# A change to a kernel

A Trainium2 kernel in raw Bass. Each change is traced through the code before it is run; then its result is given, and at the end why.

## The inputs

From the reference program:

~~~python
kernel_name = 'mk_xattn_ffn_d1_seqx_r4_ad2f57'
~~~

The reference program's inputs, by name, type and shape:

~~~text
x: float32 [4, 512, 512]
ctx_2048: float32 [4, 512, 512]
L0_xattn_Wq: float32 [512, 512]
L0_xattn_bq: float32 [512]
L0_xattn_Wkv: float32 [512, 1024]
L0_xattn_bkv: float32 [1024]
L0_xattn_Wp: float32 [512, 512]
L0_xattn_bp: float32 [512]
L0_ffn_router_w: float32 [32, 512]
L0_ffn_expert_bias: float32 [32]
L0_ffn_gate_w: float32 [32, 256, 512]
L0_ffn_up_w: float32 [32, 256, 512]
L0_ffn_down_w: float32 [32, 512, 256]
L0_ffn_shared_gate_w: float32 [256, 512]
L0_ffn_shared_up_w: float32 [256, 512]
L0_ffn_shared_down_w: float32 [512, 256]
~~~

## The kernel

This version passes the check below. Parts that the changes do not touch are left out, as marked.

~~~python
import math
from contextlib import ExitStack
import concourse.bass as bass
from concourse import mybir
F32 = mybir.dt.float32
BF16 = mybir.dt.bfloat16
I32 = mybir.dt.int32
U32 = mybir.dt.uint32
I8 = mybir.dt.int8
U8 = mybir.dt.uint8
U16 = mybir.dt.uint16
ACT = mybir.ActivationFunctionType
ALU = mybir.AluOpType
AX = mybir.AxisListType
P = 128
ROUND = 1.5 * 2.0 ** 23
def attention_and_experts(nc, x, ctx_in, wq, wkv, wp, biases, bv, router, ebias, moe_w, out):
    T, D = x.shape
    TK = ctx_in.shape[0]
    DC = D // P
    HD = 32
    H = D // HD
    TT = T // P
    KT = TK // P
    GK = KT // DC
    E = router.shape[1] // DC
    I = D // 2
    TOP = 4
    EW = moe_w.shape[2]
    HALF = TK // 2
    LAG = 6
    BEHIND = 2
    OUT_AT = (9, 11, 13, 14)
# ... lines 34 to 40 stand in the diff
    LATE = TT - EARLY
    QSCALE = 1.0 / math.sqrt(HD)
    LN255 = math.log(255.0)
    EPS = 1e-5
    PAIR = 2 * H
    acc_dram = nc.dram_tensor("acc_dram", (T + P, D), F32, kind="Internal").ap()
    xn2_dram = nc.dram_tensor("xn2_dram", (T, D + E), F32, kind="Internal").ap()
    with ExitStack() as es:
        def sb(name, shape, dt):
            return es.enter_context(nc.sbuf_tensor(name, shape, dt))
        psS = [es.enter_context(nc.psum_tensor(f"psS{c}", [P, HALF], F32)) for c in range(2)]
        psAV = [es.enter_context(nc.psum_tensor(f"psAV{c}", [P, D], F32)) for c in range(2)]
        psT = es.enter_context(nc.psum_tensor("psT", [P, D], F32))
        psP = es.enter_context(nc.psum_tensor("psP", [P, D], F32))
        psO = psAV[1]
        ident = sb("ident", [P, P], F32)
        identb = sb("identb", [P, P], BF16)
        ones3 = sb("ones3", [3, P], BF16)
        bias3 = sb("bias3", [3, 3 * D], BF16)
        logits = sb("logits", [P, TT, E], F32)
        neghalf = sb("neghalf", [P, 1], F32)
        upper = sb("upper", [P, P], BF16)
        onesb = sb("onesb", [P, P], BF16)
        ebias_sb = sb("ebias_sb", [P, E], F32)
        count = sb("count", [P, P], F32)
        count_i = sb("count_i", [P, P], I32)
        part = sb("part", [P, 2], F32)
        part_i = sb("part_i", [P, 2], I32)
        ln255 = sb("ln255", [P, 1], F32)
        WORDS = 50900
        mem = sb("mem", [P, WORDS], F32)
        at = [0]
        def cut(words, dt=F32):
            a = mem[:, at[0]:at[0] + words]
            at[0] += words
            assert at[0] <= WORDS, at[0]
            return a if dt == F32 else a.bitcast(dt)
# ... lines 78 to 93 left out
        bst = [cut(6) for _ in range(2)]
        mv = [cut(2) for _ in range(2)]
        ve = [cut(1) for _ in range(2)]
        rstd = [cut(1) for _ in range(2)]
        shift = [cut(4)[:, 0:1] for _ in range(2)]
        amax, rc, rz = cut(H), cut(H), cut(H)
        sq = [cut(H) for _ in range(2)]
        nsq = [cut(H) for _ in range(2)]
        Z = [cut(H) for _ in range(2)]
# ... lines 103 to 105 left out
        ct = [cut(D) for _ in range(4)]
# ... lines 107 to 114 left out
        ks = [cut(D) for _ in range(2)]
        kr = cut(D)
        kamax, ksc, krc = cut(H), cut(H), cut(H)
        kst = [cut(H * P // 2, BF16).rearrange("p (h j d) -> p h j d", h=H, j=4) for _ in range(2)]
        wkv_start = at[0]
        wkv_sb = cut(DC * 2 * D).rearrange("p (c n) -> p c n", c=DC)
        at[0] = phase_start
        S = [cut(TK) for _ in range(NS)]
        p8 = [cut(TK // 4, U8) for _ in range(NS)]
        pT = [cut(TK // 4, U16) for _ in range(NS)]
        pb = [cut(TK // 2, BF16).rearrange("p (j b q) -> p j b q", b=2, q=P) for _ in range(NS)]
        an = cut(D)
        anT = cut(D).rearrange("p (c t) -> p c t", c=DC)
        x1 = cut(D)
        xn2 = cut(D)
        assert at[0] >= wkv_start
        qT = [cut(H * P // 2, BF16).rearrange("p (h q) -> p h q", h=H) for _ in range(2)]
        xn2T = cut(D).rearrange("p (c t) -> p c t", c=DC)
        at[0] = 0
        absl, ex, u, lnu, inv, score, sel, full, prod, share = (
            cut(TT * E).rearrange("p (t e) -> p t e", t=TT) for _ in range(10))
        onehot = [cut(TT * E).rearrange("p (t e) -> p t e", t=TT) for _ in range(TOP)]
        maskb = cut(TT * E // 2, BF16)
        top8 = cut(TT * 8).rearrange("p (t k) -> p t k", t=TT)
        top8i = cut(TT * 8, U32).rearrange("p (t k) -> p t k", t=TT)
        topf = cut(TT * TOP).rearrange("p (t k) -> p t k", t=TT)
        slotf, slot_n, slot_i = (cut(TOP * TT).rearrange("p (k t) -> p k t", k=TOP) for _ in range(3))
        share_sum = cut(TT)
        tiles_of, ends, base, ones_e = cut(E), cut(E), cut(E), cut(E)
        ends_i = cut(E, I32)
        extraf = cut(1)
        extra_sb = cut(1, I32)
        ends_col = cut(1)
# ... lines 148 to 169 stand in the diff
                     for i in range(2)]
        lists = lists[:, 2 * place_words:]
        tile_hot = [lists[:, i * hot_words:(i + 1) * hot_words].bitcast(BF16).rearrange("p (t n) -> p t n", t=TT)
                    for i in range(2)]
        lists = lists[:, 2 * hot_words:]
        named = [lists[:, 2 * i * hot_words:2 * (i + 1) * hot_words].bitcast(BF16).rearrange(
            "p (t w n) -> p t w n", t=TT, w=2) for i in range(2)]
        assert 2 * place_words + 6 * hot_words <= (RING - FREE_RING) * EW
        bankK = (psP[:], psAV[1][:], psAV[0][:], psS[0][:, D:2 * D])
        bankT = psT[:]
        bankH = psP[:, 0:I]
        bankG = (psS[0][:, 0:D], psS[0][:, D:2 * D])
        bankY = (psS[1][:, 0:D], psS[1][:, D:2 * D])
        bankR = psAV[0][:]
        bankX = psAV[1][:]
        bankL = psAV[0][:, 0:2 * NT]
        def sem(name):
            return es.enter_context(nc.semaphore(name))
        attn_done = sem("attn_done")
        attn_ev = sem("attn_ev")
        attn_mm = sem("attn_mm")
        attn_tr = sem("attn_tr")
        av_done = sem("av_done")
        bias_in = sem("bias_in")
        bias_moved = sem("bias_moved")
        bias_part = sem("bias_part")
        key_bias_moved = sem("key_bias_moved")
        v_cp_dve = sem("v_cp_dve")
        bias_ready = sem("bias_ready")
        bias_split = sem("bias_split")
# ... lines 200 to 202 left out
        down_mm = sem("down_mm")
# ... lines 204 to 246 left out
        tokens_tr = sem("tokens_tr")
# ... lines 248 to 253 left out
        v_recip = sem("v_recip")
        v_scale = sem("v_scale")
        v_tr = sem("v_tr")
        v_whole = sem("v_whole")
        v_whole_act = sem("v_whole_act")
        w_k = sem("w_k")
        w_kv = sem("w_kv")
        w_p = sem("w_p")
        w_q = sem("w_q")
        wp_scaled = sem("wp_scaled")
        x1_ready = sem("x1_ready")
        x1_stored = sem("x1_stored")
        xT_ready = sem("xT_ready")
        x_again = sem("x_again")
        x_in = sem("x_in")
        xn2_ready = sem("xn2_ready")
        xn2_stored = sem("xn2_stored")
        xn_ready = sem("xn_ready")
        y_ready = sem("y_ready")
        spare_zero = sem("spare_zero")
        y_zero = sem("y_zero")
        s_top = sem("r_top")
        r_totals = sem("r_totals")
        r_ends = sem("r_ends")
        r_extra = sem("r_extra")
        list_made = sem("list_made")
        list_ready = sem("list_ready")
        listed = sem("listed")
        share_ready = sem("share_ready")
        share_stored = sem("share_stored")
# ... lines 284 to 291 stand in the diff
        own_again = sem("own_again")
        out_copied = sem("out_copied")
        context_in = [sem(f"context_in_{i}") for i in range(4)]
        half_max = [sem(f"half_max_{i}") for i in range(2)]
        keys_moved = [sem(f"keys_moved_{i}") for i in range(2)]
        ln_ag = [sem(f"ln_ag_{i}") for i in range(2)]
        ln_bn = [sem(f"ln_bn_{i}") for i in range(2)]
        ln_root = [sem(f"ln_root_{i}") for i in range(2)]
        out_stored = [sem(f"out_stored_{i}") for i in range(2)]
        expert_in = [sem(f"expert_in_{i}") for i in range(RING)]
        added = sem("added")
        own_in = [sem(f"own_in_{i}") for i in range(MU)]
        residual_in = [sem(f"residual_in_{i}") for i in range(MU)]
        probs_moved = [sem(f"probs_moved_{i}") for i in range(NS)]
        queries_moved = [sem(f"queries_moved_{i}") for i in range(2)]
        minus_ready = sem("minus_ready")
        ln255_ready = sem("ln255_ready")
        scores_made = [sem(f"scores_made_{i}") for i in range(2)]
        tokens_in = [sem(f"tokens_in_{i}") for i in range(4)]
        y_stored = [sem(f"y_stored_{i}") for i in range(2)]
        def due(value):
            return not isinstance(value, int) or value > 0
        def apart(eng, value):
            if not isinstance(value, int):
                eng.sem_inc(passed, 1)
        def there(t):
            return not isinstance(t, int) or 0 <= t < TT
        block = es.enter_context(nc.Block())
        def bc(ap, n):
# ... lines 321 to 349 left out
        def pe_finish(pe, t, stage, bank):
            if not there(t):
                return
            if stage == 0:
                pe.wait_ge(attn_done, t + 1)
                pe.wait_ge(query_ev, t + 3 if not isinstance(t, int) else min(t + 3, TT))
# ... lines 356 to 366 left out
        def pe_route(pe, t, stage):
            if not there(t):
                return
            if stage == 0:
                pe.wait_ge(xn2_ready, t + 1)
                pe.wait_ge(attn_ev, t + 2 if not isinstance(t, int) else min(t + 2, TT))
# ... lines 373 to 375 left out
            else:
                pe.wait_ge(router_ev, t + 1)
                pe.wait_ge(q8_ready, t + 4 if not isinstance(t, int) else min(t + 4, TT))
# ... lines 379 to 382 left out
        def pe_step(pe, tt, l):
# ... lines 384 to 397 left out
            if not isinstance(n, int) or 0 <= n - LAG < TT * H:
# ... lines 399 to 448 left out
        def dve_mean(dve, k, t):
            dve.wait_ge(ln_bn[k], t + 1)
            apart(dve, t + 1)
            if due(3 * t):
                dve.wait_ge(ln_root[k], 3 * t)
                apart(dve, t + 1)
# ... lines 455 to 460 left out
        def dve_scale(dve, t, p):
# ... lines 462 to 466 left out
            nc.vector.tensor_scalar(sq[p], amax, QSCALE / 127.0, 1e-8, ALU.mult, ALU.max).then_inc(q_scale, 1)
# ... lines 468 to 470 left out
            nc.vector.tensor_scalar(rz2, rc, QSCALE, None, ALU.mult).then_inc(q_factor, 1)
        def dve_whole(dve, t):
# ... lines 473 to 477 left out
            nc.vector.tensor_tensor(hv(q8), hv(psP[:]), bc(rz2, HD), ALU.mult).then_inc(q8_ready, 1)
        rz2 = sb("rz2", [P, H], F32)[:]
        def dve_step(dve, tt, l):
# ... lines 481 to 483 left out
            if there(t):
# ... lines 485 to 487 left out
                nc.vector.tensor_scalar(S[slot][:, 0:HALF], psS[0][:], 1.0, None, ALU.mult, ALU.max,
                                            accum_out=M[:, 2 * slot:2 * slot + 1]).then_inc(half_max[0], 1)
            if h == LAG + 1 and there(t - 1):
# ... lines 491 to 497 left out
                nc.vector.tensor_tensor(hv(an), hv(psAV[1 - p][:]), bc(rz, HD), ALU.mult).then_inc(attn_done, 1)
            if h == 15 and there(t - 1):
# ... lines 500 to 507 left out
                nc.vector.tensor_tensor(x1, psAV[1 - p][:], xr, ALU.add).then_inc(x1_ready, 1)
# ... lines 509 to 514 left out
            if there(t):
                dve.wait_ge(scores_made[1], n + 1)
                dve.wait_ge(half_max[0], n + 1)
                nc.vector.tensor_scalar(S[slot][:, HALF:TK], psS[1][:], 1.0, M[:, 2 * slot:2 * slot + 1],
                                            ALU.mult, ALU.max, accum_out=M[:, 2 * slot + 1:2 * slot + 2]).then_inc(half_max[1], 1)
            if h == 13 and there(t - 2):
                if due(t - 1):
                    dve.wait_ge(router_mm, t - 1)
                nc.vector.tensor_copy(logits[:, t - 2, :] if isinstance(t, int)
                                          else logits[:, bass.ds(t - 2, 1), :].rearrange("p a e -> p (a e)"),
# ... lines 525 to 533 left out
        def pool_root(pool, k, t):
            pool.wait_ge(ln_ag[k], t + 1)
            apart(pool, t + 1)
            nc.gpsimd.tensor_scalar(ve[k], mv[k][:, 1:2], EPS, 1.0, ALU.add, ALU.mult).then_inc(ln_root[k], 1)
            pool.wait_ge(ln_root[k], 3 * t + 1)
            apart(pool, t + 1)
            nc.gpsimd.tensor_tensor(rstd[k], ve[k], neghalf[:], ALU.pow).then_inc(ln_root[k], 1)
            pool.wait_ge(ln_root[k], 3 * t + 2)
            apart(pool, t + 1)
            nc.gpsimd.tensor_scalar(shift[k], mv[k][:, 0:1], rstd[k], -1.0, ALU.mult, ALU.mult).then_inc(ln_root[k], 1)
        def pool_normal(pool, t):
            pool.wait_ge(ln_root[0], 3 * t + 3)
            apart(pool, t + 1)
            if due(t):
                pool.wait_ge(query_tr, t)
                apart(pool, t)
            nc.gpsimd.tensor_scalar(xn, xt, rstd[0], shift[0], ALU.mult, ALU.add).then_inc(xn_ready, 1)
        def pool_spread(pool, t, p):
            pool.wait_ge(q8_ready, t + 1)
            apart(pool, t + 1)
            nc.gpsimd.tensor_scalar(nsq[p], sq[p], -1.0, 1.0, ALU.mult, ALU.mult).then_inc(minus_ready, 1)
            nc.gpsimd.tensor_scalar(qst, hv(q8).unsqueeze(2).to_broadcast([P, H, 4, HD]),
                                        1.0, 0.0, ALU.mult, ALU.add).then_inc(q_spread, 1)
        def pool_step(pool, tt, l):
            n, p, h = PAIR * tt + l, l // H, l % H
            t = 2 * tt + p
            if not isinstance(n, int) or 0 <= n - BEHIND < TT * H:
# ... lines 561 to 564 left out
                apart(pool, 16 * (use + 1))
                if due(m - NS + 1):
                    pool.wait_ge(av_done, m - NS + 1)
                    apart(pool, m - NS + 1)
                nc.gpsimd.tensor_scalar(
                    pb[slot], pT[slot].bitcast(U8).rearrange("p (j q b) -> p j b q", b=2, q=P),
                    1.0, 0.0, ALU.mult, ALU.add).then_inc(probs_ready, 1)
            if h == 1 and there(t - 2):
                pool_root(pool, 1, t - 2)
            if h == 2 and there(t - 2):
                if isinstance(t, int):
                    pool.wait_ge(ln_root[1], 3 * (t - 2) + 3)
                else:
                    pool.wait_ge(ln_root[1], 3 * t - 3)
                    apart(pool, t)
                if due(t - 2):
                    pool.wait_ge(xn2_stored, 16 * (t - 2))
                    apart(pool, t)
                    pool.wait_ge(router_tr, t - 2)
                    apart(pool, t)
                nc.gpsimd.tensor_scalar(xn2, x1, rstd[1], shift[1], ALU.mult, ALU.add).then_inc(xn2_ready, 1)
            if h == 9 and there(t + 1):
                pool.wait_ge(queries_moved[p], 16 * (tt + 1))
                apart(pool, 16 * (tt + 1))
# ... lines 589 to 593 left out
        def rows(ap, t):
            return ap[t * P:(t + 1) * P, :] if isinstance(t, int) else ap[bass.ds(t * P, P), :]
        def sp_step(sp, tt, l):
            n, p, h = PAIR * tt + l, l // H, l % H
            t = 2 * tt + p
            if h == 2 and there(t + 2):
                sp.wait_ge(xn_ready, t + 2)
                apart(sp, t + 2)
                sp.dma_start(xt, rows(x, t + 2)).then_inc(x_in, 16)
            if h == 2 and there(t - 1):
                if due(t - 1):
                    sp.wait_ge(x1_ready, t - 1)
                    apart(sp, t - 1)
                sp.dma_start(xr, rows(x, t - 1)).then_inc(x_again, 16)
            if h == 5 and there(t - 2):
                if due(t - 1):
                    sp.wait_ge(xn2_ready, t - 1)
                    apart(sp, t - 1)
                sp.dma_start(rows(xn2_dram, t - 2)[:, 0:D], xn2).then_inc(xn2_stored, 16)
            if there(t):
                slot, use = l % NS, (PAIR // NS) * tt + l // NS
                sp.wait_ge(exp_done, n + 1)
                apart(sp, n + 1)
                if due(n - NS + 1):
                    sp.wait_ge(probs_ready, n - NS + 1)
                    apart(sp, n - NS + 1)
                sp.dma_start_transpose(pT[slot].rearrange("p (j q) -> p j q", q=P),
                                           p8[slot].bitcast(U16)).then_inc(probs_moved[slot], 16)
            if h == 11 and there(t + 1):
                sp.wait_ge(q_spread, t + 2)
                apart(sp, t + 2)
                if due(H * t):
                    sp.wait_ge(scores_made[1], H * t)
                    apart(sp, H * t)
                sp.dma_start_transpose(qT[1 - p], qst.rearrange("p h j d -> p (h j d)")).then_inc(queries_moved[1 - p], 16)
            if h == 15 and there(t - 1):
                if due(t):
                    sp.wait_ge(x1_ready, t)
                    apart(sp, t)
                sp.dma_start(rows(acc_dram, t - 1), x1).then_inc(x1_stored, 16)
# ... lines 634 to 643 left out
        def pool_constants(pool):
# ... lines 645 to 650 left out
            nc.gpsimd.iota(part_i[:, 1:2], pattern=[[0, 1]], base=T, channel_multiplier=1).then_inc(r_iota, 1)
            pool.wait_ge(r_iota, 5)
            nc.gpsimd.tensor_copy(count[:], count_i[:]).then_inc(r_iota, 1)
            nc.gpsimd.tensor_copy(part[:], part_i[:]).then_inc(r_iota, 1)
        def pool_lists(pool):
            pool.wait_ge(r_iota, 7)
            blocks = count[:, 0:TT].unsqueeze(2).to_broadcast([P, TT, NT])
            for j in range(TOP):
# ... lines 659 to 661 left out
                nc.gpsimd.tensor_scalar(named[j % 2][:, :, 0, :], tile_hot[j % 2], part[:, 0:1], 1.0,
                                            ALU.mult, ALU.mult).then_inc(list_ready, 1)
                nc.gpsimd.tensor_tensor(named[j % 2][:, :, 1, :], tile_hot[j % 2], blocks, ALU.mult).then_inc(list_ready, 1)
        def pe_tokens(pe, k, l):
            pe.wait_ge(own_in[l], 16 * (k // MU + 1))
            if due(k):
                pe.wait_ge(xT_ready, k)
            for c in range(DC):
                last = nc.tensor.transpose(bankT[:, c * P:(c + 1) * P], xg[l][:, c * P:(c + 1) * P], ident[:])
            last.then_inc(tokens_tr, 1)
# ... lines 672 to 678 left out
        def pe_up(pe, k, o, w, seen=None, xo=None):
            pe.wait_ge(xT_ready, (k if seen is None else seen) + 1)
            if due(k - 1):
                pe.wait_ge(gu_ready, k - 1)
            for c in range(DC):
                last = nc.tensor.matmul(bankG[o], xT[o if xo is None else xo][:, c, :], w(c * 2 * I, 2 * I), start=(c == 0), stop=(c == DC - 1))
            last.then_inc(gu_mm, 1)
        def pe_down(pe, k, o, w):
            pe.wait_ge(hT_ready, k + 1)
            if due(k - 1):
                pe.wait_ge(y_ready, k - 1)
            for c in range(I // P):
                last = nc.tensor.matmul(bankY[o], hT[o][:, c, :], w(DC * 2 * I + c * D, D),
                                        start=(c == 0), stop=(c == I // P - 1))
            last.then_inc(down_mm, 1)
        def act_tokens(act, k, o):
            act.wait_ge(tokens_tr, k + 1)
# ... lines 696 to 698 left out
        def act_hidden(act, k, o):
            act.wait_ge(h_tr, k + 1)
            if due(k - 1):
                act.wait_ge(down_mm, k - 1)
# ... lines 703 to 713 left out
        def dve_hid(dve, k, o):
# ... lines 715 to 717 left out
            nc.vector.tensor_tensor(hid[o], sg[o], gu[o][:, I:2 * I], ALU.mult).then_inc(h_ready, 1)
        def shared_weights(at0, n):
            return shared_w[:, at0:at0 + n]
        def pe_early(pe):
# ... lines 722 to 725 left out
            for k in range(EARLY):
                o, before_o = k % 2, (k - 1) % 2
                if k + 1 < EARLY:
                    pe_tokens(pe, k + 1, (k + 1) % MU)
# ... lines 730 to 742 left out
            pe_hidden(pe, EARLY - 1, (EARLY - 1) % 2)
            pe_down(pe, EARLY - 1, (EARLY - 1) % 2, shared_weights)
# ... lines 745 to 759 left out
        def pe_experts(pe):
            pe.wait_ge(r_ends, 2)
            nc.tensor.matmul(bankX[:, E + P:E + P + NT], onesb[0:E, :], passed_hot[0:E, :],
                             start=True, stop=True).then_inc(r_totals, 1)
        def pe_list(pe, j):
            pe.wait_ge(list_made, 2 * j + 2)
            pe.wait_ge(list_ready, 2 * j + 2)
            for t in range(TT):
                last = nc.tensor.matmul(bankL[:, 0:2 * NT], place_hot[j % 2][:, t, :],
# ... lines 769 to 771 left out
        def act_early(act):
# ... lines 773 to 784 left out
            for k in range(EARLY):
                if k + 1 < EARLY:
# ... lines 787 to 790 left out
            act_hidden(act, EARLY - 1, (EARLY - 1) % 2)
        def dve_early(dve):
# ... lines 793 to 803 left out
            def early_out(k):
                o = k % 2
                dve.wait_ge(down_mm, k + 1)
                if k >= 2:
                    dve.wait_ge(y_stored[o], 16 * (k // 2))
                dve.wait_ge(residual_in[k % MU], 16 * (k // MU + 1))
                nc.vector.tensor_tensor(y[o], bankY[o], x1g[k % MU], ALU.add).then_inc(y_ready, 1)
# ... lines 811 to 817 left out
            v_.tensor_scalar(u, ex, 1.0, None, ALU.add).then_inc(r_plus, 1)
            dve.wait_ge(r_plus, 1)
            then(v_.tensor_scalar(full, u, -1.0, None, ALU.add))
# ... lines 821 to 823 left out
            then(v_.tensor_tensor(prod, prod, inv, ALU.mult))
            then(v_.tensor_tensor(prod, prod, lnu, ALU.add))
            v_.tensor_tensor(full, sel, prod, ALU.add).then_inc(r_soft, 1)
# ... lines 827 to 829 left out
            then(v_.tensor_tensor(sel, score, ebias_sb[:].unsqueeze(1).to_broadcast([P, TT, E]), ALU.add))
# ... lines 831 to 843 left out
            then(v_.tensor_tensor(full, onehot[0], onehot[1], ALU.add))
# ... lines 845 to 847 left out
            then(v_.tensor_tensor(full, full, onehot[2], ALU.add))
            then(v_.tensor_tensor(onehot[3], grid, topf[:, :, 3:4].to_broadcast([P, TT, E]), ALU.is_equal))
            hidden(2)
            then(v_.tensor_tensor(full, full, onehot[3], ALU.add))
# ... lines 852 to 854 left out
            then(v_.tensor_tensor(prod, score, full, ALU.mult))
            then(v_.tensor_reduce(share_sum, prod, AX.X, ALU.add))
            hidden(3)
            then(v_.tensor_scalar(share_sum, share_sum, 1e-20, None, ALU.add))
            then(v_.reciprocal(share_sum, share_sum))
            v_.tensor_tensor(share, prod, share_sum.unsqueeze(2).to_broadcast([P, TT, E]), ALU.mult).then_inc(share_ready, 1)
# ... lines 861 to 863 left out
            then(v_.tensor_scalar(tiles_of, bankX[:, 0:E], 1.0 / P, (P - 1.0) / P - 0.5 + 0.5 / P, ALU.mult, ALU.add))
            then(v_.tensor_scalar(tiles_of, tiles_of, ROUND, ROUND, ALU.add, ALU.subtract))
            v_.tensor_tensor_scan(ends, ones_e, tiles_of, 0.0, ALU.mult, ALU.add).then_inc(r_ends, 1)
            dve.wait_ge(r_ends, 1)
            then(v_.tensor_tensor(base, ends, tiles_of, ALU.subtract))
            then(v_.tensor_scalar(base, base, float(P), None, ALU.mult))
            gate(4)
            then(v_.tensor_tensor(sel, bankR.rearrange("p (t e) -> p t e", t=TT),
                                  base.unsqueeze(1).to_broadcast([P, TT, E]), ALU.add))
            then(v_.tensor_tensor(prod, onehot[0], sel, ALU.mult))
            hidden(4)
            then(v_.tensor_reduce(slotf[:, 0, :], prod, AX.X, ALU.add))
            then(v_.tensor_tensor(prod, onehot[1], sel, ALU.mult))
            then(v_.tensor_reduce(slotf[:, 1, :], prod, AX.X, ALU.add))
            early_out(3)
            gate(5)
            then(v_.tensor_tensor(prod, onehot[2], sel, ALU.mult))
            then(v_.tensor_reduce(slotf[:, 2, :], prod, AX.X, ALU.add))
            hidden(5)
            then(v_.tensor_tensor(prod, onehot[3], sel, ALU.mult))
            then(v_.tensor_reduce(slotf[:, 3, :], prod, AX.X, ALU.add))
            then(v_.tensor_scalar(slot_n, slotf, 1.0 / P, -0.5 + 0.5 / P, ALU.mult, ALU.add))
            then(v_.tensor_scalar(slot_n, slot_n, ROUND, ROUND, ALU.add, ALU.subtract))
            then(v_.scalar_tensor_tensor(slot_i, slot_n, -float(P), slotf, ALU.mult, ALU.add))
            tiles = count[:, 0:NT].unsqueeze(1).to_broadcast([P, TT, NT])
            places = count[:].unsqueeze(1).to_broadcast([P, TT, P])
            def tile_of(j):
                if j >= 2:
                    dve.wait_ge(list_ready, 2 * j - 2)
                v_.tensor_tensor(tile_hot[j % 2], tiles, slot_n[:, j, :].unsqueeze(2).to_broadcast([P, TT, NT]),
# ... lines 894 to 904 left out
            tile_of(1)
            early_out(5)
            gate(7)
            place_of(1)
            hidden(7)
            dve.wait_ge(r_totals, 2)
            then(v_.tensor_copy(ends_col[0:E, :], bankX[0:E, E:E + 1]))
            v_.tensor_scalar(passed_hot[0:E, :], count[0:E, 0:NT], ends_col[0:E, :], None, ALU.is_ge).then_inc(r_ends, 1)
            early_out(6)
            gate(8)
            tile_of(2)
            hidden(8)
            early_out(7)
            place_of(2)
            gate(9)
            tile_of(3)
            hidden(9)
            early_out(8)
            place_of(3)
            gate(10)
            then(v_.tensor_scalar(extraf, ends[:, E - 1:E], 0.5, -SURE / 2.0 + 0.25, ALU.mult, ALU.add))
            then(v_.tensor_scalar(extraf, extraf, ROUND, ROUND, ALU.add, ALU.subtract))
            hidden(10)
            then(v_.tensor_scalar(extraf, extraf, 0.0, None, ALU.max))
            v_.tensor_copy(extra_sb, extraf).then_inc(r_extra, 1)
            v_.tensor_copy(ends_i, ends).then_inc(r_extra, 1)
            early_out(9)
            gate(11)
            hidden(11)
# ... lines 934 to 943 stand in the diff
            early_out(11)
        def sp_early(sp):
            sp.wait_ge(av_done, TT * H)
            sp.wait_ge(router_mm, TT)
            sp.wait_ge(logits_cp, TT)
            def tokens(k):
                sp.dma_start(xg[k % MU][:, 0:D], rows(xn2_dram, k)[:, 0:D]).then_inc(own_in[k % MU], 16)
            def residual(k):
                sp.dma_start(x1g[k % MU], rows(acc_dram, k)).then_inc(residual_in[k % MU], 16)
            tokens(0)
            sp.dma_start(shared_w, moe_w[E, :, :]).then_inc(shared_in, 16)
            for k in range(1, MU):
                tokens(k)
            for k in range(MU):
                residual(k)
            for k in range(EARLY):
                if k < FREE_RING:
                    sp.dma_start(ring[:, k * EW:(k + 1) * EW], moe_w[k, :, :]).then_inc(expert_in[k], 16)
                sp.wait_ge(y_ready, k + 1)
                sp.dma_start(rows(acc_dram, k), y[k % 2]).then_inc(y_stored[k % 2], 16)
                if k + MU < EARLY:
                    sp.wait_ge(tokens_tr, k + 1)
                    tokens(k + MU)
                    residual(k + MU)
                if k == 3:
                    sp.wait_ge(share_ready, 1)
                    sp.dma_start(xn2_dram[:, D:D + E].rearrange("(t p) e -> p t e", p=P), share).then_inc(share_stored, 16)
            for m in range(LATE):
                sp.dma_start(xs[m], rows(xn2_dram, EARLY + m)[:, 0:D]).then_inc(late_in, 16)
        def sp_experts(sp):
            sp.wait_ge(listed, TOP)
            for s in range(FREE_RING, RING):
                sp.dma_start(ring[:, s * EW:(s + 1) * EW], moe_w[s, :, :]).then_inc(expert_in[s], 16)
            for s in range(RING):
                sp.wait_ge(expert_in[s], 16)
                sp.sem_inc(expert_there, 1)
            sp.wait_ge(r_extra, 2)
            for e in range(RING, E):
                s = e % RING
                done = sp.value_load(ends_i[0:1, e - RING:e - RING + 1], min_val=0, max_val=RT) + EARLY
                sp.wait_ge(down_mm, done)
                apart(sp, done)
                sp.dma_start(ring[:, s * EW:(s + 1) * EW], moe_w[e, :, :]).then_inc(expert_in[s], 16)
                if e > RING:
                    sp.wait_ge(expert_in[(e - 1) % RING], 16 * ((e - 1) // RING + 1))
                    sp.sem_inc(expert_there, 1)
            sp.wait_ge(expert_in[(E - 1) % RING], 16 * ((E - 1) // RING + 1))
            sp.sem_inc(expert_there, 1)
        def sp_late(sp):
            extra = sp.value_load(extra_sb[0:1, 0:1], min_val=0, max_val=E // 2)
            end = extra * 2 + (EARLY + SURE)
            sp.wait_ge(added, 16 * (extra * 2 + SURE))
            apart(sp, end)
            for m in range(LATE):
# ... lines 998 to 1006 stand in the diff
        FIRST = EARLY // MU
        GROUPS = SURE // MU
        def column(ap, k):
            return ap[:, k:k + 1] if isinstance(k, int) else ap[:, bass.ds(k, 1)]
        def later(kk, l):
            return not isinstance(kk, int) or MU * kk + l > EARLY
        def routed(eng, step, tail):
            eng.wait_ge(r_extra, 2)
            extra = eng.value_load(extra_sb[0:1, 0:1], min_val=0, max_val=E // 2)
            for l in range(MU):
                step(eng, FIRST, l)
            with eng.Fori(FIRST + 1, FIRST + GROUPS) as kk:
                for l in range(MU):
                    step(eng, kk, l)
            with eng.Fori(FIRST + GROUPS, FIRST + GROUPS + E // MU) as kk:
                for half in range(2):
                    with eng.If(2 * kk + half < extra + 2 * (FIRST + GROUPS)):
# ... lines 1024 to 1059 stand in the diff
            for l in range(MU):
                pool.wait_ge(tokens_in[l], 16 * ((end - EARLY + 5 + MU - 1 - l) // MU))
                apart(pool, end)
# ... lines 1063 to 1071 stand in the diff
        def expert_of(eng, k):
            return eng.value_load(column(te_sb[0:1, :], k - EARLY), min_val=0, max_val=E - 1)
        def weights_of(e):
            return lambda at0, n: ring[:, bass.ds((e % RING) * EW + at0, n)]
        def pe_gathered(pe, kk, l):
            pe.wait_ge(tokens_in[l], 16 * (kk - FIRST + 1))
            pe.wait_ge(xT_ready, MU * kk + l)
            for c in range(DC):
                last = nc.tensor.transpose(bankT[:, c * P:(c + 1) * P], xg[l][:, c * P:(c + 1) * P], ident[:])
            last.then_inc(tokens_tr, 1)
        def pe_routed(pe, kk, l):
            k, o, b = MU * kk + l, l % 2, (l - 1) % 2
            if not later(kk, l):
                pe.wait_ge(te_ready, 1)
            e = expert_of(pe, k)
            if later(kk, l):
                w_before = weights_of(expert_of(pe, k - 1))
            else:
                pe_gathered(pe, kk, l)
            pe_gathered(pe, kk + (l + 1) // MU, (l + 1) % MU)
            if later(kk, l):
                pe_hidden(pe, k - 1, b)
            pe.wait_ge(expert_there, e + 1)
            pe_up(pe, k, o, weights_of(e))
            if later(kk, l):
                pe_down(pe, k - 1, b, w_before)
        def pe_late(pe, end):
            def late_tokens(m):
                if m == 0:
                    pe.wait_ge(late_in, 16 * LATE)
                pe.wait_ge(xT_ready, end + 1 + m)
                for c in range(DC):
                    last = nc.tensor.transpose(bankT[:, c * P:(c + 1) * P], xs[m][:, c * P:(c + 1) * P], ident[:])
                last.then_inc(tokens_tr, 1)
            last_weights = weights_of(expert_of(pe, end - 1))
            late_tokens(0)
            for m in range(LATE):
                if m + 1 < LATE:
                    late_tokens(m + 1)
                pe_hidden(pe, end + (m - 1), (m + 1) % 2)
                pe_up(pe, end + m, m % 2, shared_weights, end + (m + 1), (m + 1) % 2)
                if m == 0:
                    pe_down(pe, end - 1, 1, last_weights)
                else:
                    pe_down(pe, end + (m - 1), (m + 1) % 2, shared_weights)
            pe_hidden(pe, end + (LATE - 1), (LATE - 1) % 2)
            pe_down(pe, end + (LATE - 1), (LATE - 1) % 2, shared_weights)
        def act_routed(act, kk, l):
            k, o, b = MU * kk + l, l % 2, (l - 1) % 2
            if not later(kk, l):
                act_tokens(act, k, o)
            act_tokens(act, k + 1, b)
            if later(kk, l):
                act_hidden(act, k - 1, b)
            act_silu(act, k, o)
        def act_late(act, end):
            def late_tokens(m):
                act.wait_ge(tokens_tr, end + (m + 2))
                act.wait_ge(gu_mm, end + (m - 1))
                nc.scalar.activation(xT[(m + 1) % 2].rearrange("p c t -> p (c t)"), bankT, ACT.Copy).then_inc(xT_ready, 1)
            late_tokens(0)
            for m in range(LATE):
                if m + 1 < LATE:
                    late_tokens(m + 1)
# ... lines 1136 to 1148 stand in the diff
                dve.wait_ge(te_ready, 1)
            dve_gate(dve, k, o)
            e = expert_of(dve, k)
            dve.wait_ge(tokens_tr, k + 1)
# ... lines 1153 to 1180 stand in the diff
            sp.dma_start(ct[0], rows(ctx_in, 0)).then_inc(context_in[0], 16)
            wkv_chunks = wkv.rearrange("(c p) n -> p c n", p=P)
            sp.dma_start(wkv_sb[:, :, 0:D], wkv_chunks[:, :, 0:D]).then_inc(w_k, 16)
            for r in range(1, 4):
                sp.dma_start(ct[r], rows(ctx_in, r)).then_inc(context_in[r], 16)
            def move_biases(j, moved):
                for r in range(3):
                    sp.dma_start(bias3[r:r + 1, j * D:(j + 1) * D], bias_rows[:, r, j * D:(j + 1) * D]).then_inc(moved, 16)
            sp.wait_ge(bias_split, 1)
            move_biases(1, key_bias_moved)
            sp.dma_start(wkv_sb[:, :, D:2 * D], wkv_chunks[:, :, D:2 * D]).then_inc(w_kv, 16)
            sp.dma_start(bvT, bv).then_inc(w_kv, 16)
            sp.dma_start(xt, rows(x, 0)).then_inc(x_in, 16)
            sp.dma_start(wq_sb, wq.rearrange("(c p) n -> p c n", p=P)).then_inc(w_q, 16)
            sp.dma_start(wp_sb, wp.rearrange("(c p) n -> p c n", p=P)).then_inc(w_p, 16)
            sp.dma_start(router_sb, router.rearrange("p (c e) -> p c e", c=DC)).then_inc(w_p, 16)
            sp.wait_ge(bias_split, 3)
            for j in (0, 2):
                move_biases(j, bias_moved)
            sp.wait_ge(y_zero, 1)
            sp.dma_start(acc_dram[T:T + P, :], xr).then_inc(spare_zero, 16)
            sp.dma_start(ebias_sb[:], ebias.to_broadcast([P, E])).then_inc(r_bias, 16)
            def keys(g, prefetch):
                for r in range(4):
                    i = 4 * g + r
                    if prefetch:
                        sp.wait_ge(c_tr, i + 1)
                        apart(sp, i + 1)
                        nxt = ctx_in[bass.ds((i + 4) * P, P), :] if not isinstance(i, int) else rows(ctx_in, i + 4)
                        sp.dma_start(ct[r], nxt).then_inc(context_in[r], 16)
                    sp.wait_ge(k_low, i + 1)
                    apart(sp, i + 1)
                    dst = kT[:, :, bass.ds(i * P, P)] if not isinstance(i, int) else kT[:, :, i * P:(i + 1) * P]
# ... lines 1214 to 1220 left out
            sp.dma_start(xt, rows(x, 1)).then_inc(x_in, 16)
# ... lines 1222 to 1236 left out
        def _(pool):
# ... lines 1238 to 1252 left out
            for m in range(DC // 2):
                pool.wait_ge(v8_ready, m + 1)
                apart(pool, m + 1)
# ... lines 1256 to 1258 left out
                nc.gpsimd.tensor_scalar(vTb[:, m, :], vT8[:, m, :], 1.0, 0.0, ALU.mult, ALU.add).then_inc(v_whole, 1)
# ... lines 1260 to 1263 left out
            for c in range(DC):
                nc.gpsimd.tensor_scalar(wp_sb[:, c, :], wp_sb[:, c, :], sv[:, c:c + 1], 1.0, ALU.mult, ALU.mult).then_inc(wp_scaled, 1)
# ... lines 1266 to 1271 left out
        def _(act):
            def keys(g):
# ... lines 1274 to 1287 left out
                for m in range(DC):
# ... lines 1289 to 1292 left out
                    dst = vT[:, m, bass.ds(g * D, D)] if not isinstance(g, int) else vT[:, m, g * D:(g + 1) * D]
# ... lines 1294 to 1321 left out
        def _(dve):
            def keys(g):
                for r in range(4):
# ... lines 1325 to 1329 left out
                    nc.vector.tensor_scalar(ksc, kamax, 1.0 / 127.0, 1e-8, ALU.mult, ALU.max).then_inc(k_scale, 1)
# ... lines 1331 to 1333 left out
                    nc.vector.tensor_tensor(hv(k8), hv(ps), bc(krc, HD), ALU.mult).then_inc(k_whole, 1)
                    dve.wait_ge(k_whole, i + 1)
                    nc.vector.tensor_tensor(hv(ks[r % 2]), hv(k8), bc(ksc, HD), ALU.mult).then_inc(k_ready, 1)
# ... lines 1337 to 1341 left out
                for m in range(DC):
                    dve.wait_ge(v_ev, 4 * g + m + 1)
                    src = vT[:, m, bass.ds(g * D, D)] if not isinstance(g, int) else vT[:, m, g * D:(g + 1) * D]
                    if isinstance(g, int):
# ... lines 1346 to 1351 left out
                if not isinstance(g, int):
# ... lines 1353 to 1356 left out
            for j in (1, 0, 2):
                whole = bias_sb[:, j * D:(j + 1) * D]
                for r in range(3):
                    part = bias_rows[:, r, j * D:(j + 1) * D]
                    nc.vector.tensor_copy(part, whole).then_inc(bias_split if r == 2 else bias_part, 1)
                    if r < 2:
                        parts += 1
                        dve.wait_ge(bias_part, parts)
                        nc.vector.tensor_tensor(whole, whole, part, ALU.subtract).then_inc(bias_part, 1)
# ... lines 1366 to 1372 left out
            nc.vector.tensor_scalar(sv, svm, 1.0 / 127.0, 1e-8, ALU.mult, ALU.max).then_inc(v_scale, 1)
# ... lines 1374 to 1376 left out
            for m in range(DC):
                nc.vector.tensor_scalar(vT8[:, m, :], vT[:, m, :], rv[:, m:m + 1], None, ALU.mult).then_inc(v8_ready, 1)
# ... lines 1379 to 1390 left out
        def _(pe):
# ... lines 1392 to 1400 left out
            def project_keys(g, r):
# ... lines 1402 to 1408 left out
                if isinstance(i, int) and i == 0:
                    pe.wait_ge(key_bias_moved, 48)
                nc.tensor.matmul(ps, ones3[:], bias3[:, D:2 * D], start=False, stop=True).then_inc(k_mm, 1)
            def keys(g):
                transpose_context(g, 0)
                for r in range(4):
                    if r < 3:
                        transpose_context(g, r + 1)
                    if r == 0 and isinstance(g, int):
                        pe.wait_ge(w_k, 16)
                    project_keys(g, r)
                if isinstance(g, int):
# ... lines 1421 to 1460 left out
def kernel(**inputs):
# ... lines 1462 to 1466 left out
    D = x.shape[-1]
    def expert(gate, up, down):
        return np.concatenate([_chunks(np.concatenate([gate.T, up.T], axis=1)), _chunks(down.T)], axis=1)
# ... lines 1470 to 1472 left out
    arrays = {
# ... lines 1474 to 1479 left out
        "bv": bkv[D:].reshape(-1, P).T,
        "router": _chunks(a["L0_ffn_router_w"].T),
# ... lines 1482 to 1494 left out
~~~

## The check

Each version is built for the chip and then run in the instruction-level simulator with its race detector on. The run must end, and the outputs must be finite and agree with the reference within bounds. A version can fail by a data race, a semaphore race, a deadlock, NaN or inf, wrong values, a read of memory that it has not written, or a refusal by the build. The simulator fills memory that was never written with NaN and refuses most reads of bytes that still belong to an earlier tile. The race detector takes semaphore waits and drains, with what follows from them, as order. Queue order serves between TensorE's matmuls and transposes, except in the row-tile case below; on another engine it does not order a compute instruction's write after an earlier compute instruction's read, whatever the distance. It also counts as data races, when nothing orders them, two engines on one PSUM bank and 32-partition quadrant, reads included; two matmuls from different row tiles of one tiling mode into one bank and quadrant; and two Pool instructions in which different Q7 cores both read or both write the same 16 partitions, the cores being counted from each operand's start partition. A wait on an engine's compute instruction covers its earlier compute instructions. Most reads of SBUF or PSUM bytes last written under another tensor's name are refused, padding included.

## Change 1, to the kernel above

~~~diff
--- before.py
+++ after.py
@@ -34,7 +34,7 @@
     NS = 4
     SURE = T * TOP // P
     RT = SURE + E
-    NT = RT + 6
+    NT = RT + 8
     RING = 8
     FREE_RING = 5
     EARLY = 12
@@ -148,22 +148,22 @@
         passed_hot = cut(NT // 2, BF16)
         te_sb = cut(NT, I32)
         idf, pad_of, slotf_pad = cut(NT), cut(NT), cut(NT)
-        from_sb, to_sb = cut(NT, I32), cut(NT, I32)
         MU = 4
+        rows_sb = cut(NT, I32)
+        rows_by = rows_sb.rearrange("p (g l) -> p g l", l=MU)
         shared_w = cut(EW)
         ring = cut(RING * EW)
         xg = [cut(D + E) for _ in range(MU)]
         x1g = [cut(D) for _ in range(MU)]
         xs = [cut(D) for _ in range(LATE)]
-        gidx = [cut(1, I32) for _ in range(MU)]
-        sidx = [cut(1, I32) for _ in range(2)]
+        tile_rows = [cut(2, I32) for _ in range(MU)]
         kept = [cut(1) for _ in range(2)]
         xT = [cut(D).rearrange("p (c t) -> p c t", c=DC) for _ in range(2)]
         gu = [cut(2 * I) for _ in range(2)]
         sg = [cut(I) for _ in range(2)]
         hid = [cut(I) for _ in range(2)]
         hT = [cut(I).rearrange("p (c t) -> p c t", c=I // P) for _ in range(2)]
-        y = [cut(D) for _ in range(2)]
+        y = [cut(D) for _ in range(MU)]
         lists = ring[:, FREE_RING * EW:RING * EW]
         place_words, hot_words = TT * P // 2, TT * NT // 2
         place_hot = [lists[:, i * place_words:(i + 1) * place_words].bitcast(BF16).rearrange("p (t i) -> p t i", t=TT)
@@ -284,8 +284,8 @@
         share_kept = sem("share_kept")
         te_ready = sem("te_ready")
         rows_ready = sem("rows_ready")
-        gidx_ready = sem("gidx_ready")
-        sidx_ready = sem("sidx_ready")
+        tile_rows_ready = sem("tile_rows_ready")
+        out_ready = sem("out_ready")
         shared_in = sem("shared_in")
         expert_there = sem("expert_there")
         late_in = sem("late_in")
@@ -934,10 +934,9 @@
             dve.wait_ge(listed, TOP)
             then(v_.tensor_scalar(idf, bankL[:, NT:2 * NT], float(P), -1.0, ALU.mult, ALU.add))
             then(v_.tensor_tensor(idf, idf, bankL[:, 0:NT], ALU.add))
-            v_.tensor_scalar(from_sb, idf, 0.0, None, ALU.max).then_inc(rows_ready, 1)
             then(v_.tensor_scalar(pad_of, idf, 0.0, None, ALU.is_lt))
             then(v_.tensor_scalar(slotf_pad, idf, 0.0, None, ALU.max))
-            v_.scalar_tensor_tensor(to_sb, pad_of, part[:, 1:2], slotf_pad, ALU.mult, ALU.add).then_inc(rows_ready, 1)
+            v_.scalar_tensor_tensor(rows_sb, pad_of, part[:, 1:2], slotf_pad, ALU.mult, ALU.add).then_inc(rows_ready, 1)
             early_out(10)
             dve.wait_ge(r_totals, 3)
             v_.tensor_scalar(te_sb, bankX[:, E + P:E + P + NT], E - 1.0, None, ALU.min).then_inc(te_ready, 1)
@@ -998,9 +997,8 @@
                 sp.dma_start(x1g[m], rows(acc_dram, EARLY + m)).then_inc(own_again, 16)
             sp.dma_start(out[0:EARLY * P, :], acc_dram[0:EARLY * P, :]).then_inc(out_copied, 16)
             for m in range(LATE):
-                sp.wait_ge(y_ready, end + m + 1)
-                apart(sp, end)
-                sp.dma_start(rows(out, EARLY + m), y[m % 2]).then_inc(out_stored[m % 2], 16)
+                sp.wait_ge(out_ready, m + 1)
+                sp.dma_start(rows(out, EARLY + m), y[m]).then_inc(out_stored[m % 2], 16)
             sp.wait_ge(out_copied, 16)
             for o in range(2):
                 sp.wait_ge(out_stored[o], 16 * LATE // 2)
@@ -1024,36 +1022,29 @@
                         for l in (2 * half, 2 * half + 1):
                             step(eng, kk, l)
             tail(eng, extra * 2 + (EARLY + SURE))
-        def pool_gather(pool, kk, l):
+        def pool_gather(pool, l, list_column):
+            nc.gpsimd.indirect_dma_start(out=xg[l], out_offset=None, in_=xn2_dram,
+                                         in_offset=bass.IndirectOffsetOnAxis(list_column, 0),
+                                         bounds_check=T - 1, oob_is_err=False).then_inc(tokens_in[l], 16)
+        def pool_gather_next(pool, kk, l):
             k = MU * kk + l
-            pool.wait_ge(tokens_tr, k - MU + 1)
+            pool.wait_ge(tile_rows_ready, k - EARLY + 1)
             apart(pool, k)
-            if not isinstance(kk, int) or kk > FIRST:
-                pool.wait_ge(share_kept, k - MU - EARLY + 1)
-                apart(pool, k)
-            nc.gpsimd.tensor_copy(gidx[l], column(from_sb, k - EARLY)).then_inc(gidx_ready, 1)
-            pool.wait_ge(gidx_ready, k - EARLY + 1)
+            pool.wait_ge(share_kept, k - EARLY + 1)
             apart(pool, k)
-            nc.gpsimd.indirect_dma_start(out=xg[l], out_offset=None, in_=xn2_dram,
-                                         in_offset=bass.IndirectOffsetOnAxis(gidx[l], 0)).then_inc(tokens_in[l], 16)
+            pool_gather(pool, l, tile_rows[l][:, 1:2])
         def pool_step_routed(pool, kk, l):
-            k, o = MU * kk + l, l % 2
+            k = MU * kk + l
             if not later(kk, l):
-                pool_gather(pool, kk + 1, l)
-            pool_gather(pool, kk + (l + 5) // MU, (l + 1) % MU)
-            if later(kk, l - 1):
-                pool.wait_ge(added, 16 * (k - EARLY - 1))
-                apart(pool, k)
-            nc.gpsimd.tensor_copy(sidx[o], column(to_sb, k - EARLY)).then_inc(sidx_ready, 1)
-            pool.wait_ge(sidx_ready, k - EARLY + 1)
+                pool_gather_next(pool, kk, l)
+            pool_gather_next(pool, kk + (l + 1) // MU, (l + 1) % MU)
+            pool.wait_ge(y_ready, k + 1)
             apart(pool, k)
             if later(kk, l):
                 pool.wait_ge(added, 16 * (k - EARLY))
                 apart(pool, k)
-            pool.wait_ge(y_ready, k + 1)
-            apart(pool, k)
-            nc.gpsimd.indirect_dma_start(out=acc_dram, out_offset=bass.IndirectOffsetOnAxis(sidx[o], 0), in_=y[o],
-                                         in_offset=None, compute_op=ALU.add).then_inc(added, 16)
+            nc.gpsimd.indirect_dma_start(out=acc_dram, out_offset=bass.IndirectOffsetOnAxis(tile_rows[l][:, 0:1], 0),
+                                         in_=y[l], in_offset=None, compute_op=ALU.add).then_inc(added, 16)
         def pool_tail(pool, end):
             pool.wait_ge(added, 16 * (end - EARLY))
             apart(pool, end)
@@ -1063,9 +1054,9 @@
         def pool_routed(pool):
             pool.wait_ge(rows_ready, 1)
             pool.wait_ge(share_stored, 16)
+            pool.wait_ge(tokens_tr, EARLY)
             for l in range(MU):
-                pool_gather(pool, FIRST, l)
-            pool.wait_ge(rows_ready, 2)
+                pool_gather(pool, l, rows_sb[:, l:l + 1])
             for o in range(2):
                 pool.wait_ge(y_stored[o], 16 * EARLY // 2)
             routed(pool, pool_step_routed, pool_tail)
@@ -1136,13 +1127,22 @@
                 act_hidden(act, end + (m - 1), (m + 1) % 2)
                 act_silu(act, end + m, m % 2)
             act_hidden(act, end + (LATE - 1), (LATE - 1) % 2)
-        def dve_routed_out(dve, k, o):
+        def dve_routed_out(dve, k, l):
+            o = l % 2
             dve.wait_ge(down_mm, k + 1)
-            if isinstance(k, int) and k < EARLY + 2:
+            if not isinstance(k, int):
+                dve.wait_ge(added, 16 * (k - EARLY - 3))
+            elif l < 2:
                 dve.wait_ge(y_stored[o], 16 * EARLY // 2)
+            nc.vector.tensor_scalar(y[l], bankY[o], kept[o], None, ALU.mult).then_inc(y_ready, 1)
+        def dve_tile_rows(dve, kk, l):
+            k = MU * kk + l
+            if isinstance(k, int):
+                group = rows_by[:, kk - FIRST:kk - FIRST + 2, l]
             else:
-                dve.wait_ge(added, 16 * (k - EARLY - 1))
-            nc.vector.tensor_scalar(y[o], bankY[o], kept[o], None, ALU.mult).then_inc(y_ready, 1)
+                group = rows_by[:, bass.ds(kk - FIRST, 2), l]
+                dve.wait_ge(added, 16 * (k - EARLY - 3))
+            nc.vector.tensor_copy(tile_rows[l], group).then_inc(tile_rows_ready, 1)
         def dve_routed(dve, kk, l):
             k, o, b = MU * kk + l, l % 2, (l - 1) % 2
             if not later(kk, l):
@@ -1153,28 +1153,35 @@
             if later(kk, l - 1):
                 dve.wait_ge(y_ready, k - 1)
             nc.vector.tensor_copy(kept[o], xg[l][:, bass.ds(e + D, 1)]).then_inc(share_kept, 1)
+            dve_tile_rows(dve, kk, l)
             dve_hid(dve, k, o)
             if later(kk, l):
                 dve.wait_ge(share_kept, k - EARLY)
-                dve_routed_out(dve, k - 1, b)
+                dve_routed_out(dve, k - 1, (l - 1) % MU)
         def dve_late(dve, end):
             def late_out(m):
                 dve.wait_ge(down_mm, end + m + 1)
-                dve.wait_ge(own_again, 16 * LATE)
-                if m >= 2:
-                    dve.wait_ge(out_stored[m % 2], 16 * (m // 2))
-                nc.vector.tensor_tensor(y[m % 2], bankY[m % 2], x1g[m], ALU.add).then_inc(y_ready, 1)
+                dve.wait_ge(added, 16 * (end - EARLY - MU + m + 1))
+                nc.vector.tensor_scalar(y[m], bankY[m % 2], 1.0, None, ALU.mult).then_inc(y_ready, 1)
+            def late_sum(m):
+                dve.wait_ge(y_ready, end + m + 1)
+                nc.vector.tensor_tensor(y[m], y[m], x1g[m], ALU.add).then_inc(out_ready, 1)
             for m in range(LATE):
                 dve_gate(dve, end + m, m % 2)
                 dve_hid(dve, end + m, m % 2)
                 if m == 0:
                     dve.wait_ge(share_kept, end - EARLY)
-                    dve_routed_out(dve, end - 1, 1)
-                    dve.wait_ge(added, 16 * (end - EARLY - 1))
+                    dve_routed_out(dve, end - 1, MU - 1)
+                    dve.wait_ge(added, 16 * (end - EARLY - 3))
                     dve.sem_inc(share_kept, 1)
+                    dve.sem_inc(tile_rows_ready, 1)
                 else:
                     late_out(m - 1)
-            late_out(LATE - 1)
+            dve.wait_ge(own_again, 16 * LATE)
+            for m in range(LATE - 1):
+                late_sum(m)
+            dve.wait_ge(down_mm, end + LATE)
+            nc.vector.tensor_tensor(y[LATE - 1], bankY[(LATE - 1) % 2], x1g[LATE - 1], ALU.add).then_inc(out_ready, 1)
         @block.sync
         def _(sp):
             sp.dma_start(bias_sb, biases).then_inc(bias_in, 16)
~~~

### Trace

1. The diff, in order.
- NT goes from RT + 6 to RT + 8.
- from_sb/to_sb become one rows_sb with a 4-wide view rows_by. gidx/sidx become four tile_rows pairs, and y grows from 2 to MU = 4 buffers.
- Semaphores: gidx_ready and sidx_ready go; tile_rows_ready and out_ready come.
- The from_sb write goes, so rows_ready reaches 1.
- sp_late stores y[m] on out_ready.
- Pool gathers straight from rows_sb or tile_rows with a bounds check, and scatters y[l] by tile_rows[l][:, 0:1].
- pool_routed waits tokens_tr EARLY.
- DVE gains dve_tile_rows; dve_routed_out takes l; dve_late is rebuilt.

2. Shapes. PAIR = 2 * H with `h == 15`, and the psS halves `D:2 * D`, give D = 512, I = 256. `bankR.rearrange("p (t e) -> p t e", t=TT)` is 512 wide, so TT * E = 512. y[m] for m < LATE needs LATE ≤ 4 with EARLY = 12, so TT = 16, E = 32, LATE = 4. Then SURE = 64, RT = 96, NT = 104, FIRST = 3, GROUPS = 16.

3. Space and banks? NT = 104 divides by 4, giving 26 groups. EW is 3072. The cuts sum to about 48249 words against 50900, roughly 10 KiB spare. Lists take 2 * 1024 + 6 * 832 = 7040 ≤ 9216. bankL uses 208 columns and bankX ends at 32 + 128 + 104 = 264, both inside 512. Nothing overflows.

4. Index bounds? kk is at most 26, so `bass.ds(kk - FIRST, 2)` covers groups 23 and 24 of 26. Padded slots give idf = -1, hence row T + p. The gather drops it by `bounds_check=T - 1, oob_is_err=False`; the scatter writes it into the P spare rows of acc_dram. In range.

5. Is rows_sb written before DVE reads it? rows_sb precedes te_sb on DVE, and the first routed trip executes `dve.wait_ge(te_ready, 1)`, which covers earlier DVE instructions. Pool waits rows_ready 1. Both reads are ordered.

6. Skipped gather rows leave old bytes. Columns 0:D of xg[l] were filled by `tokens(k)`. Columns D:D+E come only from gathers, so a padded row of tiles 12 to 15 takes `kept` from older attention bytes in mem. Which buffer lay there depends on omitted lines. Its product goes only to spare rows, so output values do not depend on it; NaN on the way remains possible but unshown.

7. tile_rows reuse. At step k DVE writes pair l, holding tiles k and k + 4. The scatter of k - 4 is number k - 15, and the line waits `16 * (k - EARLY - 3)`, the same number. The gather that read column 1 is the one for tile k; DVE has waited `tokens_tr, k + 1`, which PE gives after tokens_in. Both old readers are done.

8. xg reuse. `pool_gather_next` waits share_kept k - 11, and DVE incremented it after tokens_tr k + 1. PE's and DVE's reads of xg[l] are therefore finished before the overwrite. The initial gathers have `pool.wait_ge(tokens_tr, EARLY)`.

9. Gather count and cycles. Four initial, one extra in the first step, then one per step: n + 5, as pool_tail's `+5` expects. Pool step k needs DVE step k + 1, which needs the scatter of k - 3 and a gather issued at pool step k - 3 for PE's next tile; both are older. The last step asks for tile_rows_ready and share_kept of end, given by the two `sem_inc` lines after scatter end - 4. No cycle appears.

10. y reuse inside the loop. y[l] at k was last read by the scatter of k - 4, number k - 15. dve_routed_out waits that. At tile 15, called with kk = 4, the value is 0, and y[3] has no earlier reader. y[0] and y[1] have `y_stored[o]` for 96. This holds in steady state.

11. The tail: is end always a multiple of 4? `end = extra * 2 + (EARLY + SURE)` = 76 + 2 * extra. The Fori's `If(2 * kk + half < extra + 2 * (FIRST + GROUPS))` admits two-step halves. For extra = 8, end = 92 and the last tile has l = 3. For extra = 7, end = 90 and the last step is 89, with l = 1. extraf is a rounding of ends * 0.5 - SURE / 2 + 0.25, so nothing forces it even.

12. Even extra, end = 92. `dve_routed_out(dve, end - 1, MU - 1)` fills y[3]; Pool's last step scatters y[3]. late_out(m) waits number end - 15 + m, exactly the scatter of end - 4 + m, the last reader of y[m]. The final y[3] write follows own_again, which SP issues after every scatter. Clean.

13. Odd extra, end = 90. DVE writes tile 89 into y[3], waiting added number 74, the scatter of tile 85. The last reader of y[3] was tile 87, number 76. Does something else order it? DVE's tokens_tr and gu_mm waits reach back to gathers issued by pool step 85, and share_kept is its own. Nothing covers scatter 87, so the write and that read are unordered.

14. It continues: Pool's step 89 has l = 1 and scatters `in_=y[l]`, y[1], which holds tile 85's result rather than tile 89's. late_out(0) waits number 75 while y[0]'s reader is tile 88, number 77; late_out(1) waits 76 while y[1]'s reader is number 78. If tile 89 is real, its sum is wrong as well.

15. Which parity occurs? With 32 experts the padding adds about 16 tiles to SURE, spread by one or two; extra = 8 covers 15 and 16, while 13, 14, 17 and 18 give 7 or 9. The printed lines do not give the counts, so parity is near even odds.

16. sp_late and the last sums: out_ready climbs to 4, with waits m + 1; late_sum waits `y_ready, end + m + 1`. PE's last pe_down needs y_ready end + 2 and late_out supplies it. These are closed.

17. Weighing: the tail assumes end ≡ 0 mod 4, while the loop lets it be 2 mod 4. With odd extra the first fault met is the unordered y[3] write against the scatter of end - 3, before any wrong sum is compared. With even extra every traced access closes. The forecast leans narrowly to a data race.

Verdict before the run: it fails with a data race (chance of passing: 45 in 100).

### Result

The version failed with a data race.

~~~text
RaceCondition: Single-core race (core 0)
WRITE(mem) without proper synchronization with prior op READ(mem) that updates added to 1216, but this WRITE only waited on added >= 1184. The prior op is SDMA packets on SWDGE queue 0 (qPoolDynamic) engines 0,1,2,3,4,5,6,7,8,9,10,11,12,13,14,15 (#156 on engine 0).
Prior Instruction I-2272 :  PL DMACopy out=[dt.float32@acc_dram_set:[[512, 2176], [1, 512]]] in=[dt.float32@mem_set+47737:[[50900, 128], [1, 512]], dt.int32@mem_set+42613:[[50900, 128], [1, 1]], R[Pool_last_index_2270]] queue=qPoolDynamic mode=Copy oob_is_err=True cce_op=AluOpType.add single_packet=False ant_dge_precooked=False  update:S[added]+=16
Current Instruction I-5474 : DVE TensorScalarPtr wait:S[added]>=R[DVE_tmp_5471] out=[dt.float32@mem_set+47737:[[50900, 128], [1, 512]]] in=[dt.float32@psS1_set+512:[[1024, 128], [1, 512]], dt.float32@mem_set+42616:[[50900, 128], [1, 1]]] op0=AluOpType.mult reverse0=False op1=AluOpType.bypass reverse1=False apply_transpose=False is_tensor_scalar_addr=False is_scalar_tensor_tensor=False is_tensor_tensor_scan=False negate_second_output=False  update:S[y_ready]++1
~~~

## Trying a fix

Step 13 found this fault. READ: `added` 1216 = 16 * 76, tile 87's scatter of y[3]. WRITE: `dve_routed_out(dve, end - 1, MU - 1)`, waiting 1184 = 16 * 74; end is 90, extra 7. Making extra even also mends steps 13 and 14's fixed buffers and counts.

~~~diff
--- before.py
+++ after.py
@@ -923,8 +923,8 @@
             place_of(3)
             gate(10)
-            then(v_.tensor_scalar(extraf, ends[:, E - 1:E], 0.5, -SURE / 2.0 + 0.25, ALU.mult, ALU.add))
+            then(v_.tensor_scalar(extraf, ends[:, E - 1:E], 0.25, -SURE / 4.0 + 0.375, ALU.mult, ALU.add))
             then(v_.tensor_scalar(extraf, extraf, ROUND, ROUND, ALU.add, ALU.subtract))
             hidden(10)
-            then(v_.tensor_scalar(extraf, extraf, 0.0, None, ALU.max))
+            then(v_.tensor_scalar(extraf, extraf, 0.0, 2.0, ALU.max, ALU.mult))
             v_.tensor_copy(extra_sb, extraf).then_inc(r_extra, 1)
             v_.tensor_copy(ends_i, ends).then_inc(r_extra, 1)
~~~

The factor rounds (ends - SURE) / 4 up, and doubling keeps extra even and at most 16. Thirteen or fourteen extra tiles now give extra 8 and end 92, where every tail buffer matches its wait. The added tiles have idf = -1, hence row T + p, so they reach only spare rows, and expert E - 1 is resident. No semaphore count or space changes. The risk is a later fault in the tail that this race hid, or stale gather columns. Chance of passing: 84 in 100.

The patched version passed the check.

The run confirms that an even `extra` clears the race; it was not run on a chip. The patch cures the fault: `end` is a multiple of 4. It gives up the two-step stop, so two padded tiles may be added. "No semaphore count or space changes" is too wide: with `end` 92, `added` reaches 16 * 80, not 16 * 78. No printed assert holds `EARLY + SURE` to a multiple of 4.

## Why change 1 failed

The rule, from the code and the message: the wait must cover the last scatter of the buffer being written. Before the change there were two y buffers, and `end` was always even, so `dve_routed_out(dve, end - 1, 1)` named the right one and its wait `16 * (k - EARLY - 1)` covered that buffer's reader.

A chip could be harmed too. Vector may overwrite y[3] while the DMA still reads it, and by the code Pool scatters y[1], which never received tile 89's result, for tile 89. The second harms a sum only if tile 89 is real, that is with fourteen extra tiles and not thirteen. The Trainium skill, under "DMA: Bandwidth & Descriptors", says that the ordering a kernel author has over a DMA is its completion semaphore.

The trace in hindsight. The forecast was right, and by the reported cause. Steps 11 and 13 decided it.

Step 3's total of 48249 words matches the message: 47737 + 512.

The result settles step 15's doubt about parity: extra was 7. Step 15's estimate of 16 extra tiles was a guess.

Step 14's further faults, the stale y[1] scatter and the short `late_out` waits, were not reached by the failing run. The patched version has neither, since its `end` is a multiple of 4: the last tile has l = 3, and each `late_out` wait names its buffer's last reader. Step 6's possible NaN rested on omitted lines; the patch leaves those gathers as they were, and the patched version passes.

To carry over. When a rotation over two buffers becomes one over four, while the loop can still stop after a pair, check the code after the loop for a fixed slot such as `MU - 1`. Compute the last index modulo four for each allowed end, and match the slot against the reader that the wait covers.
